# A change to a kernel

A Trainium2 kernel in raw Bass. Each change is traced through the code before it is run; then its result is given, and at the end why.

## The inputs

The reference program's inputs, by name, type and shape:

~~~text
x: float32 [32, 64, 128]
ctx_1024: float32 [32, 64, 128]
L0_xattn_Wq: float32 [128, 128]
L0_xattn_bq: float32 [128]
L0_xattn_Wk: float32 [128, 128]
L0_xattn_bk: float32 [128]
L0_xattn_Wv: float32 [128, 128]
L0_xattn_bv: float32 [128]
L0_xattn_Wo: float32 [128, 128]
L0_xattn_bo: float32 [128]
L0_ffn_w_gate: float32 [128, 8]
L0_ffn_w_g: float32 [8, 128, 176]
L0_ffn_w_u: float32 [8, 128, 176]
L0_ffn_w_d: float32 [8, 176, 128]
L1_xattn_Wq: float32 [128, 128]
L1_xattn_bq: float32 [128]
L1_xattn_Wk: float32 [128, 128]
L1_xattn_bk: float32 [128]
L1_xattn_Wv: float32 [128, 128]
L1_xattn_bv: float32 [128]
L1_xattn_Wo: float32 [128, 128]
L1_xattn_bo: float32 [128]
L1_ffn_gate_w: float32 [128, 8]
L1_ffn_W1: float32 [8, 128, 512]
L1_ffn_b1: float32 [8, 512]
L1_ffn_W2: float32 [8, 512, 128]
L1_ffn_b2: float32 [8, 128]
~~~

## The kernel

This version passes the check below. Parts that the changes do not touch are left out, as marked.

~~~python
import itertools
from contextlib import ExitStack
import numpy as np
import concourse.bass as bass
from concourse import mybir
F32 = mybir.dt.float32
F16 = mybir.dt.float16
BF16 = mybir.dt.bfloat16
U32 = mybir.dt.uint32
ALU = mybir.AluOpType
ACT = mybir.ActivationFunctionType
AX = mybir.AxisListType
P = 128
SEQ = 64
PER_TILE = P // SEQ
D = 128
HEADS = 16
HD = D // HEADS
PAIRS = HEADS // 2
QUADS = 4
# ... lines 21 to 26 stand in the diff
HID0 = EXPERTS * M0
STEPS0 = HID0 // P
STEPS1 = M1 // P
# ... lines 30 to 32 left out
G = 4
# ... lines 34 to 37 left out
SLOTS = 2048
ST = 256
# ... lines 40 to 43 left out
LOADS = 4
# ... lines 45 to 49 left out
def positive_wait(eng, sem, value):
    if not isinstance(value, int) or value > 0:
        eng.wait_ge(sem, value)
def build(nc, a, out):
    tokens = a["x"].shape[0] * a["x"].shape[1]
    TILES = tokens // P
    GROUPS = TILES // G
    GT = G * P
    with ExitStack() as ctx:
        def sb(name, shape, dt):
            return ctx.enter_context(nc.sbuf_tensor(name, shape, dt))
        def sems(names, suffix=""):
            return {n: ctx.enter_context(nc.semaphore(n + suffix)) for n in names.split()}
        x = sb("x_res", [P, TILES, D], F32)
        mv = sb("mean_var", [P, TILES, 2], F32)
        rstd = sb("rstd", [P, TILES], F32)
        mv_now = sb("mv_now", [P, 2 * G, 2], F32)
        act_warm = sb("act_warm", [P, 2], F32)
        zero_eps = sb("zero_eps", [P, 2], F32)
# ... lines 69 to 73 left out
        ident16 = sb("ident16", [P, P], F16)
        iota8 = sb("iota8", [P, EXPERTS], F32)
        expert_rows = sb("expert_rows", [P, HID0], F16)
# ... lines 77 to 82 stand in the diff
        bias16 = sb("bias16", [P, 6], F32)
        bv_cols = sb("bv_cols", [P, 2, 2, 64], F16)
        bias_sum = sb("bias_sum", [33, 2, P], F32)
        bias_raw = sb("bias_raw", [33, 2, P], F32)
        bias_hi = sb("bias_hi", [33, 2, P], F16)
        bias_rows = sb("bias_rows", [P, 2, P], F16)
# ... lines 89 to 93 left out
        gate_w = sb("gate_w", [P, 2, 2, EXPERTS], F16)
        b2_rows = sb("b2_rows", [P, EXPERTS, D], F16)
        before16 = sb("before16", [P, P], F16)
        every16 = sb("every16", [P, P], F16)
# ... lines 98 to 109 left out
        keys = sb("keys", [P, 2, QUAD, tokens], F16)
        q_T = sb("q_T", [P, 2, tokens], F16)
        vals_flat = sb("vals", [P, 2 * TILES * PER_TILE * PAIRS * 2 * VW], F16)
        vals = vals_flat[:, :].rearrange("p (i t b a h v) -> p i t b a h v", i=2, t=TILES, b=PER_TILE, a=PAIRS, h=2)
# ... lines 114 to 176 left out
        comb16 = carve([TILES, P], F16)
# ... lines 178 to 194 left out
        own, to_now = (carve([2, 2], F32) for n in range(2))
# ... lines 196 to 198 left out
        xs_T = fx[:, 1, :].bitcast(F16).rearrange("p (m i k) -> p m i k", m=2, i=2)
        hid1 = area[:, 2048:6144].bitcast(F16).rearrange("p (n i k) -> p n i k", n=8, i=2)
        ys = [part[:, n, :, :] for part in (area[:, 6144:7168].rearrange("p (n h d) -> p n h d", n=4, h=2),
                                            fx[:, 2:4, :].rearrange("p g (m h d) -> p (g m) h d", m=2, h=2)) for n in range(4)]
        ps = ctx.enter_context(nc.psum_tensor("ps", [P, 8, 512], F32))
        half_bank = [ps[:, b, :].bitcast(F16) for b in range(8)]
        m_bank = ps[:, 7, 2 * P:2 * P + P // 2].bitcast(BF16)
# ... lines 206 to 212 stand in the diff
        F = [sems("xh xt_ps xt_hi lg_ps lg top idx ex pr up act hi lo down "
                  + ("gu xd xt_lo oh cb c16 ct_ps ct_a ct_d res t1 gt", "sa a16 rk_ps rk bs place tbl b1_ps b1 slots_ps xs_hi xs_lo gate y "
                     "tok nm wq sc ld0 ld1 ld2 ld3 so0 so1 so2 so3 so4 so5 so6 so7 sum0 sum1 sum2 sum3 add")[l], f"_f{l}") for l in range(2)]
# ... lines 216 to 229 left out
        x_dram = a["x"].rearrange("b s d -> (b s) d").rearrange("(t p) d -> p t d", p=P)
# ... lines 231 to 236 left out
            return next((p for p, (t0, t1) in enumerate(SORT_PARTS) if t == t1 + 2), None)
        def part_ranked(t):
# ... lines 239 to 249 stand in the diff
            sp.dma_start(ident[:, :], a["ident"]).then_inc(s["ids"], 16)
            def load_weights(l):
                for n in range(4 * l, 4 * l + 4):
                    sp.dma_start(w_raw[:, n, :], a[W_NAMES[n]]).then_inc((s["ld_w0"], s["ld_w1"])[l], 16)
            load_weights(0)
# ... lines 255 to 262 stand in the diff
                sp.wait_ge(KV["k_lo"], GROUPS * l + n1)
                if l == 1:
                    sp.wait_ge(A["s_ps"], TILES)
                for n in range(QUADS):
                    for j in range(QUAD):
                        rows = slice(32 * n + HD * j, 32 * n + HD * j + HD)
                        sp.dma_start(keys[rows, :, j, r], k_T[rows, :, r]).then_inc((KV["kd0"], KV["kd1"])[part], 16)
            sp.wait_ge(s["ones"], 1)
            sp.dma_start(two_rows[:, :], a["two_rows"]).then_inc(s["ld_s"], 16)
            for n, name in enumerate(["L0_xattn_bo", "L1_xattn_bo"]):
                for r in (0, 32):
                    sp.dma_start(bias_raw[r:r + 1, n, :], a[name].rearrange("(o p) -> o p", o=1)).then_inc(s["ld_s"], 16)
            sp.dma_start(gate_raw[:, 0, :], a["L0_ffn_w_gate"]).then_inc(s["ld_s"], 16)
# ... lines 276 to 283 stand in the diff
            for dst, name in ((iota8, "iota8"), (expert_rows, "expert_rows"), (table, "table"), (before16, "before16"), (filler_rows, "filler")):
                sp.dma_start(dst[:, :], a[name]).then_inc(s["init"], 16)
            def load_chunk(c):
                sp.dma_start(w_stage[:, c % 2, :].rearrange("p (a b) -> p a b", b=chunks[c].shape[2]),
# ... lines 288 to 293 stand in the diff
                r = slice(EXPERTS * SLOTS // FILLS * n, EXPERTS * SLOTS // FILLS * (n + 1))
                sp.dma_start(sorted_rows[r, :].rearrange("(p m r) w -> p m (r w)", p=P, m=2), filler).then_inc(s["init"], 16)
# ... lines 296 to 309 left out
            rows = [sp.value_load(row_i[0:1, j:j + 1], min_val=0, max_val=EXPERTS * SLOTS) for j in range(LOADS)]
            sp.wait_ge(q["sa"], 2 * 16 * EARLY)
            for j in range(MT):
# ... lines 313 to 315 left out
                if j >= LOADS:
                    sp.wait_ge(q["slots_ps"], j - LOADS + 1)
                    sp.wait_ge(q["gate"], j - LOADS + 1)
                    rows.append(sp.value_load(row_i[0:1, j:j + 1], min_val=0, max_val=EXPERTS * SLOTS))
                row = rows[j]
                sp.dma_start(slots32[:, j % LOADS, :, :].bitcast(U32), sorted_rows[bass.ds(row, ST), :].rearrange("(p h) w -> p h w", h=2)).then_inc(LD[j % LOADS], 16)
# ... lines 322 to 326 left out
            for g in range(GROUPS):
                for h in range(2):
                    t0 = G * g + 2 * h
                    sp.wait_ge(q["add"], (G + 2) * g + G + h + 1)
                    sp.dma_start(out_dram[:, t0:t0 + 2, :], x[:, t0:t0 + 2, :]).then_inc(s["out_d"], 16)
# ... lines 332 to 346 stand in the diff
                nc.scalar.activation(k_T[:, 0, g * GT:(g + 1) * GT], ps[:, 2 + g % 2, :], ACT.Identity,
# ... lines 348 to 356 stand in the diff
                positive_wait(act, KV["q_ps"], n - 1)
                nc.scalar.activation(xT32[:, g % 2, :], ps[:, 6, :], ACT.Copy).then_inc(KV["xt"], 1)
            def queries_high(l, g):
                n = GROUPS * l + g
                act.wait_ge(KV["q_ps"], n + 1)
                nc.scalar.activation(q_T[:, 0, g * GT:(g + 1) * GT], ps[:, 7, :], ACT.Identity,
                                     bias=bias16[:, 3 * l:3 * l + 1]).then_inc(KV["q_hi"], 1)
            def split_high(n):
                c, r = n // 4, slice(n % 4 * HID0 // 4, (n % 4 + 1) * HID0 // 4)
                act.wait_ge(s["ch0_in"], 16 * 3)
                nc.scalar.activation(w_out[c][:, 0, r], w_stage0[c][:, r], ACT.Copy, scale=WSCALE).then_inc(s["ch_hi"], 1)
# ... lines 368 to 467 left out
            def experts1():
# ... lines 469 to 513 left out
                for g in range(GROUPS):
                    act.wait_ge(SUM[g], 32)
                    for t in range(G * g, G * g + G):
                        nc.scalar.activation(sums[:, 1, t, :], sums[:, 1, t, :], ACT.Copy, scale=prob[:, t, 1:2]).then_inc(q["wq"], 1)
            weights_high(0)
            act.wait_ge(s["col_ps"], 1)
# ... lines 520 to 526 stand in the diff
            context_high(0)
            context_high(1)
            for g in range(GROUPS):
# ... lines 530 to 553 left out
            attention(1)
            sort_rows()
            experts1()
# ... lines 557 to 579 stand in the diff
                    row_normalise(0, t)
            def attention(l):
                q = A
                def step(t):
                    T = TILES * l + t
                    if l == 1 and alive(t - 2):
                        j = t - 2
                        pool.wait_ge(s["ag"], j + 3 * TILES + 1)
                        nc.gpsimd.tensor_tensor(rstd[:, j:j + 1], mv[:, j, 1:2], minus_half[:, 0:1], ALU.pow).then_inc(s["rs"], 1)
                    if l == 0 and alive(t - 2):
                        j = t - 2
# ... lines 591 to 598 stand in the diff
                        positive_wait(pool, q["mt_ps"], T + 2)
                        m4 = mx[:, v, :].rearrange("p (n j) -> p n j", n=QUADS)
                        m_hi, m_lo = (m_cols[:, v, :].rearrange("p (n c j) -> p n c j", n=QUADS, j=QUAD)[:, :, c, :] for c in range(2))
                        nc.gpsimd.tensor_copy(m_hi, m4).then_inc(q["mh"], 1)
                        pool.wait_ge(q["mh"], T + 4)
                        nc.gpsimd.tensor_tensor(m_lo, m4, m_hi, ALU.subtract).then_inc(q["ml"], 1)
                    if alive(t + 1):
# ... lines 606 to 608 left out
                        nc.gpsimd.tensor_tensor(pT[:, (t + 1) % 2, 1, 4:8, :].rearrange("p a b -> p (a b)"), p_f[:, (t + 1) % 2, :],
                                                pT[:, (t + 1) % 2, 0, 4:8, :].rearrange("p a b -> p (a b)"), ALU.subtract).then_inc(q["p_lop"], 1)
# ... lines 611 to 615 left out
            def scatter(t):
# ... lines 617 to 620 left out
                pool.wait_ge(q["xh"], t + 1)
                for c in range(2):
                    nc.gpsimd.indirect_dma_start(out=sorted_rows, out_offset=bass.IndirectOffsetOnAxis(ap=place[:, t, c:c + 1], axis=0),
                                                 in_=rows32[:, t, :].bitcast(U32), in_offset=None).then_inc(q["sa"] if t < EARLY else q["sc"], 16)
            def output_bias_rows():
                pool.wait_ge(s["rs"], 2 * TILES)
# ... lines 627 to 637 stand in the diff
            for n in range(N0):
                pool.wait_ge(q["hi"], n + 1)
                nc.gpsimd.tensor_tensor(hid[:, n % 4, 1, :], gated[:, n % 4, :], hid[:, n % 4, 0, :],
                                        ALU.subtract).then_inc(q["lo"], 1)
# ... lines 642 to 655 left out
            for j in range(MT):
                pool.wait_ge(q["gate"], j + 1)
                pool.wait_ge(q["y"], j + 1)
                for h in range(2):
                    nc.gpsimd.indirect_dma_start(out=expert_sums, out_offset=bass.IndirectOffsetOnAxis(ap=to_row[:, j, h:h + 1], axis=0),
                                                 in_=ys[j % OUTS][:, h, :], in_offset=None).then_inc(SO[j % OUTS], 16)
        @block.vector
        def _(dve):
            def spread(t, slot):
                nc.vector.bn_stats(stats[:, slot, :], x[:, t, :]).then_inc(s["st"], 1)
            def mean_var(slot):
                nc.vector.bn_aggr(mv_now[:, slot, :], stats[:, slot, :]).then_inc(s["agg"], 1)
            nc.vector.memset(col_raw[:, :], 0.0).then_inc(s["ones"], 1)
            nc.vector.memset(zero_eps[:, 0:1], 0.0)
            nc.vector.memset(wait_carrier[:, :], 0.0).then_inc(s["ones"], 1)
            nc.vector.memset(zero_eps[:, 1:2], EPS).then_inc(s["ones"], 1)
            nc.vector.memset(bias_rows[:, :, :], 0.0).then_inc(s["ones"], 1)
# ... lines 673 to 684 stand in the diff
                dve.wait_ge(s["bv"], 2)
                for l in range(2):
                    nc.vector.tensor_tensor(bv_cols[:, l, 1, 0:64:32], bias16[:, 3 * l + 2:3 * l + 3].broadcast_to([P, 2]), bv_cols[:, l, 0, 0:64:32],
                                            ALU.subtract).then_inc(s["bv"], 1)
            def output_bias():
                dve.wait_ge(s["bo_ps"], 1)
                for r in (0, 32):
                    nc.vector.scalar_tensor_tensor(bias_sum[r:r + 1, :, :], bias_raw[r:r + 1, :, :], ASCALE ** 2,
                                                   ps[r:r + 1, 6, 0:2 * P].rearrange("p (l d) -> p l d", l=2), ALU.mult, ALU.add).then_inc(s["bo"], 1)
# ... lines 694 to 697 left out
                nc.vector.tensor_tensor(bias_rows[32:33, :, :], bias_sum[32:33, :, :], bias_hi[32:33, :, :], ALU.subtract).then_inc(s["bo"], 1)
            def group_statistics(g):
                dve.wait_ge((s["ld_x0"], s["ld_x1"], s["ld_x2"], s["ld_x3"])[g], 16)
                positive_wait(dve, s["agg"], G * (g - 1))
# ... lines 702 to 713 stand in the diff
                nc.vector.tensor_copy(ident16[:, :], ident[:, :])
                nc.vector.tensor_copy(identb[:, :], ident[:, :]).then_inc(s["ones"], 1)
            def small_operands():
                nc.vector.tensor_scalar(gate_w[:, 0, 0, :], gate_raw[:, 0, :], WSCALE, None, ALU.mult).then_inc(s["small_hi"], 1)
                dve.wait_ge(s["small_hi"], 1)
                nc.vector.scalar_tensor_tensor(gate_w[:, 0, 1, :], gate_raw[:, 0, :], WSCALE, gate_w[:, 0, 0, :],
                                               ALU.mult, ALU.subtract).then_inc(s["small_lo"], 1)
            def keys_low(l, g):
                dve.wait_ge(KV["k_hi"], GROUPS * l + g + 1)
                r = slice(g * GT, (g + 1) * GT)
# ... lines 724 to 733 stand in the diff
                nc.vector.scalar_tensor_tensor(q_T[:, 1, r], ps[:, 7, :], bias16[:, 3 * l:3 * l + 1], q_T[:, 0, r],
                                               ALU.add, ALU.subtract).then_inc(KV["q_lo"], 1)
            def attention(l):
# ... lines 737 to 739 left out
                def statistics(t):
                    dve.wait_ge(q["res"], TILES * l + t + 1)
# ... lines 742 to 748 stand in the diff
                    if l == 1:
                        dve.wait_ge(s["agg"], t + 3 * TILES + 1)
                        nc.vector.tensor_scalar(mv[:, t, 1:2], mv_now[:, t % 2, 1:2], EPS, None, ALU.add).then_inc(s["ag"], 1)
                def row_shift(t):
                    dve.wait_ge(s["rs"], t + 3 * TILES + 1)
                    nc.vector.scalar_tensor_tensor(shift[:, t:t + 1], mv_now[:, t % 2, 0:1], -1.0, rstd[:, t:t + 1],
                                                   ALU.mult, ALU.mult).then_inc(F[1]["nm"], 1)
                def step(t):
# ... lines 757 to 765 left out
                    if alive(t - 1):
# ... lines 767 to 771 left out
                        for b in range(PER_TILE):
                            rows = slice(64 * b, 64 * b + 64)
# ... lines 774 to 960 left out
            def routing(l):
# ... lines 962 to 988 left out
                nc.vector.tensor_tensor(comb, one_hot[:, 0, :, :], one_hot[:, 1, :, :], ALU.add).then_inc(q["cb"], 1)
                dve.wait_ge(q["cb"], 1)
                nc.vector.tensor_copy(comb16[:, :, HI_ROW:HI_ROW + EXPERTS], comb).then_inc(q["c16"], 1)
                dve.wait_ge(q["c16"], 1)
                nc.vector.tensor_tensor(comb16[:, :, LO_ROW:LO_ROW + EXPERTS], comb, comb16[:, :, HI_ROW:HI_ROW + EXPERTS],
                                        ALU.subtract).then_inc(q["c16"], 1)
                activated(0)
                dve.wait_ge(q["ct_ps"], 1)
                nc.vector.tensor_copy(combT[:, 0:tokens // 2], half_bank[6]).then_inc(q["ct_d"], 1)
            def activated(n):
                q = F[0]
                dve.wait_ge(q["act"], n + 1)
                nc.vector.scalar_tensor_tensor(act_f[:, n % 4, :], ps[:, 2 + n % 2, :], 1 / WSCALE, act_f[:, n % 4, :],
# ... lines 1002 to 1009 stand in the diff
                nc.vector.tensor_scalar(logits[:, t0:t1, :], ps[:, part_bank[p], 0:(t1 - t0) * EXPERTS].rearrange("p (t e) -> p t e", e=EXPERTS),
                                        1 / WSCALE, None, ALU.mult).then_inc(q["lg"], 1)
# ... lines 1012 to 1022 left out
            def experts0():
                q = F[0]
                nc.vector.memset(wait_carrier[:, :], 0.0).then_inc(q["res"], 1)
                for n in range(N0):
# ... lines 1027 to 1032 left out
                    for h in range(2):
                        if (n - h) % K0 in CHUNK_STEPS:
# ... lines 1035 to 1037 left out
                            nc.vector.scalar_tensor_tensor(w12[:, 1, c, r], w_stage[:, c % 2, r], WSCALE, w12[:, 0, c, r],
                                                           ALU.mult, ALU.subtract).then_inc(s["ch_lo"], 1)
                    if n > STEPS0 and (n - 4) % STEPS0 == 0:
                        residual0(n // STEPS0 - 1)
            def residual0(g):
                q = F[0]
                dve.wait_ge(q["down"], STEPS0 * (g + 1))
                nc.vector.scalar_tensor_tensor(
                    x[:, G * g:G * g + G, :].rearrange("p t d -> p (t d)"), ps[:, 6 + g % 2, :], 1 / WSCALE,
                    x[:, G * g:G * g + G, :].rearrange("p t d -> p (t d)"), ALU.mult, ALU.add).then_inc(q["res"], 1)
                n = 2 * TILES + G * g
                dve.wait_ge(q["res"], g + 2)
                dve.wait_ge(s["agg"], n)
# ... lines 1051 to 1057 stand in the diff
                q = F[1]
                def arrive(j):
                    m = j % LOADS
                    dve.wait_ge(q["xs_hi"], j + 1)
                    nc.vector.tensor_tensor(xs_T[:, j % 2, 1, :], ps[:, 4 + j % 2, 0:ST], xs_T[:, j % 2, 0, :], ALU.subtract).then_inc(q["xs_lo"], 1)
                    dve.wait_ge(LD[m], 16 * (j // LOADS + 1))
                    nc.vector.tensor_scalar(own[:, j % 2, :], slots32[:, m, :, D], tile_e[:, j:j + 1], -float(SLOTS), ALU.is_equal, ALU.mult).then_inc(q["rk"], 1)
                    dve.wait_ge(q["rk"], next(rank_steps))
                    nc.vector.tensor_tensor(to_now[:, j % 2, :], own[:, j % 2, :], slots32[:, m, :, D + 2], ALU.add).then_inc(q["rk"], 1)
# ... lines 1067 to 1076 left out
                        nc.vector.tensor_copy(hid1[:, n % 8, 0, :], act_f[:, n % 4, :]).then_inc(q["hi"], 1)
                        dve.wait_ge(q["hi"], n + 1)
                        nc.vector.tensor_tensor(hid1[:, n % 8, 1, :], act_f[:, n % 4, :], hid1[:, n % 8, 0, :], ALU.subtract).then_inc(q["lo"], 1)
# ... lines 1080 to 1086 left out
                for g in range(GROUPS):
                    dve.wait_ge(SUM[g], 32)
                    for t in range(G * g, G * g + G):
                        nc.vector.scalar_tensor_tensor(x[:, t, :], sums[:, 0, t, :], prob[:, t, 0:1], x[:, t, :], ALU.mult, ALU.add).then_inc(q["add"], 1)
                    for h in range(2):
                        t0 = G * g + 2 * h
                        dve.wait_ge(q["add"], (G + 2) * g + G + h)
                        dve.wait_ge(q["wq"], t0 + 2)
                        nc.vector.tensor_tensor(x[:, t0:t0 + 2, :], x[:, t0:t0 + 2, :], sums[:, 1, t0:t0 + 2, :], ALU.add).then_inc(q["add"], 1)
            def context_low(g):
# ... lines 1097 to 1118 stand in the diff
            weights_low(1)
            attention(0)
            routing(0)
# ... lines 1122 to 1136 left out
        def _(pe):
# ... lines 1138 to 1142 left out
            def transpose_weights(l):
                pe.wait_ge((s["ld_w0"], s["ld_w1"])[l], 16 * 4)
                for n in range(4):
                    mm = pe.transpose(ps[:, 6, n * P:(n + 1) * P], w_raw[:, 4 * l + n, :], ident[:, :])
                mm.then_inc(s["wt_ps"], 1)
            def W(l, which):
                n = 4 * l + "qkvo".index(which)
                return wT[:, 0, n, :], wT[:, 1, n, :]
            def transpose_context(g):
                pe.wait_ge((s["ld_c0"], s["ld_c1"], s["ld_c2"], s["ld_c3"])[g], 16)
                positive_wait(pe, s["ct_lo"], g - 1)
                for n in range(G):
# ... lines 1155 to 1161 stand in the diff
                    pe.wait_ge(F[0]["gt"], N0 - 1 + g)
# ... lines 1163 to 1177 stand in the diff
                n = GROUPS * l + g
                pe.wait_ge(KV["xh"], TILES * l + G * g + G)
                positive_wait(pe, KV["xt"], n)
                for k in range(G):
                    mm = pe.transpose(ps[:, 6, k * P:(k + 1) * P], fx[:, row_slot(l, g), k * P:(k + 1) * P], ident[:, :])
                mm.then_inc(KV["xt_ps"], 1)
            def project_queries(l, g):
                n = GROUPS * l + g
                pe.wait_ge(KV["xt"], n + 1)
# ... lines 1187 to 1193 stand in the diff
                mm.then_inc(s["bo_ps"], 1)
# ... lines 1195 to 1201 stand in the diff
                    if alive(t + 1):
# ... lines 1203 to 1209 stand in the diff
                                mm = pe.transpose(ps[:, 4 + h, n * P:(n + 1) * P], probs[:, (t + 1) % 2, c:c + P], ident[:, :])
                            mm.then_inc(q["p_ps"], 1)
# ... lines 1212 to 1265 left out
                    if alive(t):
# ... lines 1267 to 1274 left out
                        for n in range(PAIRS):
                            w = PER_TILE * 2 * VW
                            mm = three(ps[:, 6, n * w:(n + 1) * w].rearrange("p (b v) -> p b v", b=PER_TILE), (pT[:, t % 2, 0, n, :], pT[:, t % 2, 1, n, :]),
                                       [vals[:, i, t, :, n, :, :].rearrange("p b h v -> p b (h v)") for i in range(2)])
                        mm.then_inc(q["o_ps"], 1)
                def scores(t, v, odd):
                    for first, i in ((0, 0), (0, 1), (2, 0), (0, 2), (2, 1), (2, 2)):
                        n = first + odd
                        rows = slice(32 * n, 32 * n + 32)
                        qi, ki = ((0, 0), (0, 1), (1, 0))[i]
                        for b in range(PER_TILE):
                            tok = slice(P * t + SEQ * b, P * t + SEQ * b + SEQ)
                            mm = pe.matmul(ps[64 * b:64 * b + 64, 2 * v + n // 2, HALF // 2 * odd:HALF // 2 * (odd + 1)].rearrange("p (j k) -> p j k", j=QUAD),
# ... lines 1288 to 1301 left out
            def sort_step(t):
                q = F[1]
                i = part_ranked(t)
                if i is not None:
# ... lines 1306 to 1312 left out
                    for j in range(t0, t1):
                        mm = pe.matmul(ps[:, 7, 384:392], every16[:, :], chosen16[:, j, :], start=(j == t0), stop=(j == t1 - 1))
# ... lines 1315 to 1327 left out
            def turn_part(l, p):
# ... lines 1329 to 1336 left out
                for t in range(t0, t1):
# ... lines 1338 to 1341 left out
                    mm = pe.transpose(ps[:, part_bank[p], (t - t0) * P:(t - t0 + 1) * P], rows_now[t // G][:, t % G * P:(t % G + 1) * P], ident[:, :])
                mm.then_inc(q["xt_ps"], 1)
            def part_logits(l, p):
# ... lines 1345 to 1348 left out
                for t in range(t0, t1):
                    r = slice(t * P, (t + 1) * P)
                    mm = three(ps[:, part_bank[p], (t - t0) * EXPERTS:(t - t0 + 1) * EXPERTS], (xTa[:, 0, r], xTa[:, 1, r]),
                               (gate_w[:, l, 0, :], gate_w[:, l, 1, :]))
                mm.then_inc(q["lg_ps"], 1)
            def routing(l):
# ... lines 1355 to 1364 left out
                for t in range(TILES):
                    c = (t % 8) * P
                    mm = pe.transpose(half_bank[6 + t // 8][:, c:c + P], comb16[:, t, :], ident16[:, :])
                    if t % 8 == 7:
                        mm.then_inc(q["ct_ps"], 1)
            def down(dst, h, w, first, last):
                for t in range(G):
                    r = slice(t * P, (t + 1) * P)
                    mm = three(dst[:, r], (h[:, 0, r], h[:, 1, r]), w, start=first and t == 0, stop=last, skip_group_check=True)
# ... lines 1374 to 1407 left out
            def experts1():
                q = F[1]
                def turn(j):
                    pe.wait_ge(LD[j % LOADS], 16 * (j // LOADS + 1))
                    positive_wait(pe, q["xs_lo"], j - 1)
                    for h in range(2):
                        mm = pe.transpose(ps[:, 4 + j % 2, h * P:(h + 1) * P], slots32[:, j % LOADS, h, 0:D], ident[:, :])
                    mm.then_inc(q["slots_ps"], 1)
                def first_biases(part):
                    t0, t1 = ((0, MT0), (MT0, MT))[part]
                    pe.wait_ge(q["tbl"], 3 * part + 3)
                    for f in range(STEPS1):
                        c = ST + f * (t1 - t0)
                        mm = pe.matmul(ps[:, (3, 6)[part], c:c + t1 - t0], b1_rows[:, f * P:(f + 1) * P], own_e[0:EXPERTS, t0:t1], start=True, stop=True)
                    mm.then_inc(q["b1_ps"], 1)
                def up(j, e):
                    pe.wait_ge(q["xs_lo"], j + 1)
                    for u in range(2):
                        n = 2 * j + u
                        positive_wait(pe, q["act"], 2 * (n - 3))
                        for f2 in range(2):
                            f = 2 * u + f2
                            fs = slice(f * P, (f + 1) * P)
                            mm = three(ps[:, n % 4, f2 * ST:(f2 + 1) * ST], (w1[:, 0, e, fs], w1[:, 1, e, fs]),
                                       (xs_T[:, j % 2, 0, :], xs_T[:, j % 2, 1, :]))
                        mm.then_inc(q["up"], 1)
                def down(j, e):
# ... lines 1435 to 1440 left out
                    for f in range(STEPS1):
# ... lines 1442 to 1445 left out
                        for h in range(2):
                            r = slice((2 * (f % 2) + h) * P, (2 * (f % 2) + h + 1) * P)
                            mm = three(dst[h], (hid1[:, n % 8, 0, r], hid1[:, n % 8, 1, r]), w,
# ... lines 1449 to 1502 left out
def constants():
    rows = np.zeros((P, HID0), np.float16)
    for r in (HI_ROW, LO_ROW):
        rows[r + np.arange(HID0) // M0, np.arange(HID0)] = 1
    two = np.zeros((P, P), np.float16)
    two[[0, 32]] = 1
# ... lines 1509 to 1521 left out
    earlier = (lane < np.arange(P)[None, :]).astype(np.float16)
# ... lines 1523 to 1539 left out
~~~

## The check

Each version is built for the chip and then run in the instruction-level simulator with its race detector on. The run must end, and the outputs must be finite and agree with the reference within bounds. A version can fail by a data race, a semaphore race, a deadlock, NaN or inf, wrong values, a read of memory that it has not written, or a refusal by the build. The simulator fills memory that was never written with NaN and refuses most reads of bytes that still belong to an earlier tile. The race detector takes semaphore waits and drains, with what follows from them, as order. Queue order serves between TensorE's matmuls and transposes, except in the row-tile case below; on another engine it does not order a compute instruction's write after an earlier compute instruction's read, whatever the distance. It also counts as data races, when nothing orders them, two engines on one PSUM bank and 32-partition quadrant, reads included; two matmuls from different row tiles of one tiling mode into one bank and quadrant; and two Pool instructions in which different Q7 cores both read or both write the same 16 partitions, the cores being counted from each operand's start partition. A wait on an engine's compute instruction covers its earlier compute instructions. Most reads of SBUF or PSUM bytes last written under another tensor's name are refused, padding included.

## Change 1, to the kernel above

~~~diff
--- before.py
+++ after.py
@@ -21,6 +21,7 @@
 QUAD = HEADS // QUADS
 HALF = HEADS * SEQ // 2
 VW = HD + 1
+WV_PAD = 2 * (P + HD)
 EXPERTS = 8
 M0 = 176
 M1 = 512
@@ -77,6 +78,7 @@
         two_rows = sb("two_rows", [P, P], F16)
         w_raw = sb("w_raw", [P, 8, P], F32)
         wT = sb("wT", [P, 2, 8, P], F16)
+        wv_flat = [w_raw[:, 4 * l:4 * l + 4, :].rearrange("p n d -> p (n d)")[:, 64:64 + 2 * WV_PAD // 2].bitcast(F16) for l in range(2)]
         col_raw = sb("col_raw", [P, P], F32)
         cols = sb("cols", [P, P], F32)
         N_B1 = EXPERTS * STEPS1
@@ -206,7 +208,7 @@
         PARTS = ((0, 4), (4, 8), (8, 12), (12, 15), (15, 16))
         part_bank = (0, 1, 2, 3, 5)
         POOL_ROWS = 15
-        s = sems("ld_x0 ld_x1 ld_x2 ld_x3 ld_c0 ld_c1 ld_c2 ld_c3 ld_w0 ld_w1 ld_k ld_s col_ps cols ids ones wt_ps wt_hi wt_lo ct_ps ct_hi ct_lo "
+        s = sems("ld_x0 ld_x1 ld_x2 ld_x3 ld_c0 ld_c1 ld_c2 ld_c3 ld_w0 ld_w1 ld_k ld_s col_ps cols ids ones wt_ps wt_hi wt_lo ct_ps ct_hi ct_lo ng "
                  "small_hi small_lo zero st agg ag rs out_d ch0_in ch_in0 ch_in1 ch_hi ch_lo init bv bo_ps bo b2")
         KV = sems("k_ps k_hi k_lo v_ps v_hi v_lo kd0 kd1 xh xt_ps xt q_ps q_hi q_lo", "_kv")
         A = sems("s_half s_ps mx mh ml mt_ps mt fold ex p_ps p_hi p_f p_lo p_lop o_ps rd on ot_ps ot y_ps res", "_a")
@@ -239,11 +241,14 @@
             return part_chosen(t - 1)
         def row_slot(l, g):
             return g if l else g % 2
-        def value_parts(j, h2):
-            rows = slice(64 * h2, 64 * h2 + 64)
-            f = ps[rows, 4 + j % 2, :].rearrange("p (s a h v) -> p s a h v", s=4, h=2, v=HD)[:, :, :, h2, :]
-            hi, lo = (vals[rows, c, 2 * j:2 * j + 2, :, :, h2, 0:HD].rearrange("p t b a v -> p (t b) a v") for c in range(2))
+        def value_parts(j):
+            f = ps[:, 4 + j % 2, :].rearrange("p (s v) -> p s v", v=HD)
+            hi, lo = (vals[:, c, 2 * j:2 * j + 2, :, :, :, 0:HD].rearrange("p t b a h v -> p (t b a h) v") for c in range(2))
             return hi, lo, f
+        def value_weights(l, i):
+            own = wv_flat[l][:, WV_PAD * i:WV_PAD * (i + 1)].rearrange("p (h c) -> p h c", h=2)[:, :, 0:P]
+            return own.rearrange("p h (a w) -> p h a w", a=PAIRS)[:, :, :, 0:HD], wT[:, i, 4 * l + 2, :].rearrange("p (a h v) -> p h a v", h=2, v=HD)
+        key_words = keys[:, :, :, :].rearrange("p i j k -> p (i j k)").bitcast(F32).rearrange("p (c k) -> p c k", c=2 * QUAD)
         block = ctx.enter_context(nc.Block())
         @block.sync
         def _(sp):
@@ -255,8 +260,6 @@
             for g in range(GROUPS):
                 sp.dma_start(ctx_raw[:, G * g:G * (g + 1), :], c_dram[:, G * g:G * (g + 1), :]).then_inc(
                     (s["ld_c0"], s["ld_c1"], s["ld_c2"], s["ld_c3"])[g], 16)
-            for g in range(GROUPS):
-                sp.dma_start(x[:, G * g:G * (g + 1), :], x_dram[:, G * g:G * (g + 1), :]).then_inc((s["ld_x0"], s["ld_x1"], s["ld_x2"], s["ld_x3"])[g], 16)
             def place_keys(l, part):
                 n0, n1 = ((0, 1), (1, GROUPS))[part]
                 r = slice(GT * n0, GT * n1)
@@ -276,8 +279,7 @@
             sp.dma_start(gate_raw[:, 1, :], a["L1_ffn_gate_w"]).then_inc(s["ld_s"], 16)
             sp.dma_start(ones_raw, a["minus_ones"]).then_inc(s["ld_s"], 16)
             load_weights(1)
-            sp.wait_ge(s["zero"], 4)
-            sp.wait_ge(s["ones"], 5)
+            sp.wait_ge(s["zero"], 5)
             place_keys(0, 0)
             for c in range(3):
                 sp.dma_start(w_stage0[c].rearrange("p (a b) -> p a b", b=w_in[c].shape[2]), w_in[c]).then_inc(s["ch0_in"], 16)
@@ -288,6 +290,7 @@
                              chunks[c]).then_inc((s["ch_in0"], s["ch_in1"])[c % 2], 16)
             load_chunk(0)
             load_chunk(1)
+            sp.wait_ge(s["zero"], 6)
             place_keys(0, 1)
             sp.wait_ge(s["init"], 16 * 5)
             for n in range(FILLS):
@@ -332,15 +335,27 @@
             sp.wait_ge(s["out_d"], 16 * 2 * GROUPS)
         @block.scalar
         def _(act):
+            def load_rows(g):
+                act.dma_start(x[:, G * g:G * (g + 1), :], x_dram[:, G * g:G * (g + 1), :]).then_inc((s["ld_x0"], s["ld_x1"], s["ld_x2"], s["ld_x3"])[g], 16)
+            load_rows(0)
             act.wait_ge(s["ones"], 1)
             for n, name in enumerate(["L0_xattn_bq", "L0_xattn_bk", "L0_xattn_bv", "L1_xattn_bq", "L1_xattn_bk", "L1_xattn_bv"]):
                 act.dma_start(col_raw[N_B1 + n:N_B1 + n + 1, :], a[name].rearrange("(o p) -> o p", o=1)).then_inc(s["ld_k"], 16)
+            for g in range(1, GROUPS):
+                load_rows(g)
             def weights_high(l):
                 act.wait_ge(s["wt_ps"], l + 1)
                 nc.scalar.activation(wq32[:, l, :], ps[:, 6, 0:P], ACT.Copy, scale=ASCALE).then_inc(s["wt_hi"], 1)
                 nc.scalar.activation(wo32[:, l, :], ps[:, 6, 3 * P:4 * P], ACT.Copy, scale=ASCALE).then_inc(s["wt_hi"], 1)
                 nc.scalar.activation(wT[:, 0, 4 * l + 1:4 * l + 4, :], ps[:, 6, P:4 * P].rearrange("p (a b) -> p a b", a=3),
                                      ACT.Copy, scale=ASCALE).then_inc(s["wt_hi"], 1)
+                act.wait_ge(s["wt_hi"], 4 * l + 3)
+                if l == 0:
+                    act.wait_ge(s["zero"], 2)
+                else:
+                    act.wait_ge(s["zero"], 7)
+                own, turned = value_weights(l, 0)
+                nc.scalar.activation(own, turned, ACT.Copy).then_inc(s["wt_hi"], 1)
             def keys_high(l, g):
                 n = GROUPS * l + g
                 act.wait_ge(KV["k_ps"], n + 1)
@@ -348,9 +363,8 @@
                                      bias=bias16[:, 3 * l + 1:3 * l + 2]).then_inc(KV["k_hi"], 1)
             def values_high(l, j):
                 act.wait_ge(KV["v_ps"], 2 * GROUPS * l + j + 1)
-                for h2 in range(2):
-                    hi, lo, f = value_parts(j, h2)
-                    nc.scalar.activation(hi, f, ACT.Copy).then_inc(KV["v_hi"], 1)
+                hi, lo, f = value_parts(j)
+                nc.scalar.activation(hi, f, ACT.Copy).then_inc(KV["v_hi"], 1)
             def turned_queries(l, g):
                 n = GROUPS * l + g
                 act.wait_ge(KV["xt_ps"], n + 1)
@@ -520,7 +534,6 @@
             nc.scalar.activation(cols[:, :], ps[:, 5, 0:P], ACT.Copy)
             nc.scalar.activation(bias16[:, :], ps[:, 5, N_B1:N_B1 + 6], ACT.Copy, scale=ASCALE).then_inc(s["cols"], 1)
             act.wait_ge(s["cols"], 1)
-            act.wait_ge(s["zero"], 3)
             def context_high(g):
                 act.wait_ge(s["ct_ps"], g + 1)
                 nc.scalar.activation(ctx_T[:, 0, g * GT:(g + 1) * GT], ps[:, g % 2, :], ACT.Copy).then_inc(s["ct_hi"], 1)
@@ -557,23 +570,31 @@
         @block.gpsimd
         def _(pool):
             nc.gpsimd.memset(minus_half[:, :], -0.5).then_inc(s["zero"], 1)
-            nc.gpsimd.memset(vals_flat[:, :].bitcast(F32), 0.0).then_inc(s["zero"], 1)
+            pool.wait_ge(s["wt_ps"], 1)
+            nc.gpsimd.memset(wv_flat[0].bitcast(F32), 0.0).then_inc(s["zero"], 1)
+            nc.gpsimd.memset(vals[:, :, :, :, :, :, HD:VW].rearrange("p i t b a h o -> p (i t b a h) o"), 0.0).then_inc(s["zero"], 1)
             nc.gpsimd.memset(bv_cols[:, :, :, :].rearrange("p l i c -> p (l i c)").bitcast(F32), 0.0).then_inc(s["zero"], 1)
-            nc.gpsimd.memset(keys[:, 1, :, :].rearrange("p j k -> p (j k)").bitcast(F32), 0.0).then_inc(s["zero"], 1)
-            nc.gpsimd.memset(comb16.rearrange("p t c -> p (t c)").bitcast(F32), 0.0).then_inc(s["zero"], 1)
-            nc.gpsimd.memset(every16[:, :], 1.0).then_inc(s["zero"], 1)
-            nc.gpsimd.memset(b2_rows[:, :, :].rearrange("p e d -> p (e d)").bitcast(F32), 0.0).then_inc(s["zero"], 1)
+            nc.gpsimd.memset(key_words[:, :, 0:GT // 2], 0.0).then_inc(s["zero"], 1)
+            def later_zeros():
+                nc.gpsimd.memset(key_words[:, :, GT // 2:tokens // 2], 0.0).then_inc(s["zero"], 1)
+                pool.wait_ge(s["wt_ps"], 2)
+                nc.gpsimd.memset(wv_flat[1].bitcast(F32), 0.0).then_inc(s["zero"], 1)
+                nc.gpsimd.memset(comb16.rearrange("p t c -> p (t c)").bitcast(F32), 0.0).then_inc(s["zero"], 1)
+                nc.gpsimd.memset(every16[:, :], 1.0).then_inc(s["zero"], 1)
+                nc.gpsimd.memset(b2_rows[:, :, :].rearrange("p e d -> p (e d)").bitcast(F32), 0.0).then_inc(s["zero"], 1)
             def rstds(t, width, n, slot=0):
                 pool.wait_ge(s["agg"], n + width)
-                nc.gpsimd.tensor_tensor(mv[:, bass.ds(t, width), :], mv_now[:, slot:slot + width, :],
-                                        zero_eps[:, :].unsqueeze(1).broadcast_to([P, width, 2]), ALU.add).then_inc(s["ag"], width)
+                nc.gpsimd.tensor_tensor(mv[:, bass.ds(t, width), 1:2], mv_now[:, slot:slot + width, 1:2],
+                                        zero_eps[:, 1:2].unsqueeze(1).broadcast_to([P, width, 1]), ALU.add).then_inc(s["ag"], width)
                 pool.wait_ge(s["ag"], n + width)
                 nc.gpsimd.tensor_tensor(rstd[:, bass.ds(t, width)], mv[:, bass.ds(t, width), 1:2].rearrange("p a o -> p (a o)"),
                                         minus_half[:, 0:1].broadcast_to([P, width]), ALU.pow).then_inc(s["rs"], width)
+                nc.gpsimd.tensor_scalar(mv[:, bass.ds(t, width), 0:1], mv_now[:, slot:slot + width, 0:1], -1.0, 0.0, ALU.mult, ALU.add).then_inc(s["ng"], width)
             def row_normalise(l, t):
                 pool.wait_ge(s["rs"], 2 * l * TILES + G * (t // G + 1))
+                pool.wait_ge(s["ng"], 2 * l * TILES + G * (t // G + 1))
                 nc.gpsimd.tensor_scalar(fx[:, row_slot(l, t // G), (t % G) * P:(t % G + 1) * P], x[:, t, :], mv[:, t, 0:1], rstd[:, t:t + 1],
-                                        ALU.subtract, ALU.mult).then_inc(KV["xh"], 1)
+                                        ALU.add, ALU.mult).then_inc(KV["xh"], 1)
             def queries_normalise(g):
                 positive_wait(pool, KV["xt_ps"], g - 1)
                 for t in range(G * g, G * g + G):
@@ -591,8 +612,9 @@
                         rstds(j, 1, j + TILES, j % 2)
                         if j < POOL_ROWS:
                             pool.wait_ge(s["rs"], j + (2 * l + 1) * TILES + 1)
+                            pool.wait_ge(s["ng"], j + (2 * l + 1) * TILES + 1)
                             nc.gpsimd.tensor_scalar(rows_now[j // G][:, j % G * P:(j % G + 1) * P], x[:, j, :], mv[:, j, 0:1], rstd[:, j:j + 1],
-                                                    ALU.subtract, ALU.mult).then_inc(F[l]["xh"], 1)
+                                                    ALU.add, ALU.mult).then_inc(F[l]["xh"], 1)
                     if alive(t + 3):
                         v = (t + 3) % 2
                         pool.wait_ge(q["mx"], 2 * T + 8)
@@ -627,11 +649,12 @@
                 pool.wait_ge(s["b2"], 34)
                 nc.gpsimd.tensor_tensor(b2_rows[32:33, :, :], b2_raw[32:33, :, :], b2_hi[32:33, :, :], ALU.subtract).then_inc(s["b2"], 1)
                 pool.wait_ge(s["b2"], 35)
-            pool.wait_ge(s["zero"], 4)
+            pool.wait_ge(s["zero"], 5)
             pool.wait_ge(s["ones"], 2)
             for g in range(GROUPS):
                 rstds(G * g, G, G * g, g % 2 * G)
                 queries_normalise(g)
+            later_zeros()
             attention(0)
             output_bias_rows()
             q = F[0]
@@ -673,12 +696,18 @@
             dve.wait_ge(s["ones"], 4)
             nc.vector.memset(m_cols[:, 0, :], 0.0)
             nc.vector.memset(m_cols[:, 1, :], 0.0)
-            nc.vector.memset(keys[:, 0, :, :].rearrange("p j k -> p (j k)").bitcast(F32), 0.0).then_inc(s["ones"], 1)
             def weights_low(l):
-                dve.wait_ge(s["wt_hi"], 3 * l + 3)
+                dve.wait_ge(s["wt_hi"], 4 * l + 3)
                 nc.vector.scalar_tensor_tensor(wT[:, 1, 4 * l + 1:4 * l + 4, :].rearrange("p a b -> p (a b)"), ps[:, 6, P:4 * P], ASCALE,
                                                wT[:, 0, 4 * l + 1:4 * l + 4, :].rearrange("p a b -> p (a b)"),
                                                ALU.mult, ALU.subtract).then_inc(s["wt_lo"], 1)
+                dve.wait_ge(s["wt_lo"], 2 * l + 1)
+                if l == 0:
+                    dve.wait_ge(s["zero"], 2)
+                else:
+                    dve.wait_ge(s["zero"], 7)
+                own, turned = value_weights(l, 1)
+                nc.vector.tensor_copy(own, turned).then_inc(s["wt_lo"], 1)
             def value_bias_columns():
                 for l in range(2):
                     nc.vector.tensor_copy(bv_cols[:, l, 0, 0:64:32], bias16[:, 3 * l + 2:3 * l + 3].broadcast_to([P, 2])).then_inc(s["bv"], 1)
@@ -702,12 +731,11 @@
                 for t in range(G):
                     spread(G * g + t, g % 2 * G + t)
                 dve.wait_ge(s["st"], G * g + G)
-                positive_wait(dve, s["ag"], G * (g - 1))
+                positive_wait(dve, s["ng"], G * (g - 1))
                 for t in range(G):
                     mean_var(g % 2 * G + t)
-            weights_low(0)
             def constant_parts():
-                dve.wait_ge(s["zero"], 2)
+                dve.wait_ge(s["zero"], 3)
                 for h2 in range(2):
                     r = slice(64 * h2, 64 * h2 + 64)
                     nc.vector.memset(vals[r, 0, :, :, :, h2, HD:VW].rearrange("p t b a o -> p (t b a) o"), 1.0).then_inc(s["ones"], 1)
@@ -724,10 +752,9 @@
                 nc.vector.scalar_tensor_tensor(k_T[:, 1, r], ps[:, 2 + g % 2, :], bias16[:, 3 * l + 1:3 * l + 2], k_T[:, 0, r],
                                                ALU.add, ALU.subtract).then_inc(KV["k_lo"], 1)
             def values_low(l, j):
-                for h2 in range(2):
-                    dve.wait_ge(KV["v_hi"], 4 * GROUPS * l + 2 * j + h2 + 1)
-                    hi, lo, f = value_parts(j, h2)
-                    nc.vector.tensor_tensor(lo, f, hi, ALU.subtract).then_inc(KV["v_lo"], 1)
+                dve.wait_ge(KV["v_hi"], 2 * GROUPS * l + j + 1)
+                hi, lo, f = value_parts(j)
+                nc.vector.tensor_tensor(lo, f, hi, ALU.subtract).then_inc(KV["v_lo"], 1)
             def queries_low(l, g):
                 dve.wait_ge(KV["q_hi"], GROUPS * l + g + 1)
                 r = slice(g * GT, (g + 1) * GT)
@@ -742,7 +769,9 @@
                     positive_wait(dve, s["agg"], t + ((2 * l + 1) * TILES - 1))
                     spread(t, t % 2)
                     dve.wait_ge(s["st"], t + (2 * l + 1) * TILES + 1)
-                    positive_wait(dve, s["ag"], t + ((2 * l + 1) * TILES - 1))
+                    positive_wait(dve, s["ng"], min(t + ((2 * l + 1) * TILES - 1), 3 * TILES))
+                    if l == 1:
+                        positive_wait(dve, s["ag"], t + (3 * TILES - 1))
                     if l == 1:
                         positive_wait(dve, F[1]["nm"], t - 1)
                     mean_var(t % 2)
@@ -1002,8 +1031,9 @@
                                                ALU.mult, ALU.mult).then_inc(q["t1"], 1)
             def normalise(l, t):
                 dve.wait_ge(s["rs"], t + (1 + (2 * l + 1) * TILES))
+                dve.wait_ge(s["ng"], t + (1 + (2 * l + 1) * TILES))
                 nc.vector.tensor_scalar(rows_now[t // G][:, t % G * P:(t % G + 1) * P], x[:, t, :], mv[:, t, 0:1], rstd[:, t:t + 1],
-                                        ALU.subtract, ALU.mult).then_inc(F[l]["xd"], 1)
+                                        ALU.add, ALU.mult).then_inc(F[l]["xd"], 1)
             def rank(q, p):
                 t0, t1 = PARTS[p]
                 dve.wait_ge(q["lg_ps"], p + 1)
@@ -1051,7 +1081,7 @@
                 for t in range(G):
                     spread(G * g + t, t)
                 dve.wait_ge(s["st"], n + G)
-                dve.wait_ge(s["ag"], n)
+                dve.wait_ge(s["ng"], n)
                 for t in range(G):
                     mean_var(t)
             def experts1():
@@ -1097,22 +1127,23 @@
                 dve.wait_ge(s["ct_hi"], g + 1)
                 r = slice(g * GT, (g + 1) * GT)
                 nc.vector.tensor_tensor(ctx_T[:, 1, r], ps[:, g % 2, :], ctx_T[:, 0, r], ALU.subtract).then_inc(s["ct_lo"], 1)
+            group_statistics(0)
+            weights_low(0)
             context_low(0)
+            group_statistics(1)
             context_low(1)
-            group_statistics(0)
-            group_statistics(1)
             dve.wait_ge(s["cols"], 1)
             for g in range(GROUPS):
                 keys_low(0, g)
                 values_low(0, 2 * g)
                 values_low(0, 2 * g + 1)
-                if g == 0:
-                    value_bias_columns()
-                    constant_parts()
                 if g + 2 < GROUPS:
                     group_statistics(g + 2)
                     context_low(g + 2)
                 if g == 2:
+                    value_bias_columns()
+                    constant_parts()
+                if g == 3:
                     dve.wait_ge(s["ld_s"], 16 * (1 + 4 + 2 + 1))
                     nc.vector.tensor_copy(minus_ones[:, :], ones_raw).then_inc(s["ones"], 1)
                 queries_low(0, g)
@@ -1155,7 +1186,8 @@
                     mm = pe.transpose(ps[:, g % 2, n * P:(n + 1) * P], ctx_raw[:, G * g + n, :], ident[:, :])
                 mm.then_inc(s["ct_ps"], 1)
             def project_keys(l, g):
-                pe.wait_ge(s["wt_lo"], l + 1)
+                pe.wait_ge(s["wt_lo"], 2 * l + 2)
+                pe.wait_ge(s["wt_hi"], 4 * l + 4)
                 pe.wait_ge(s["ct_lo"], g + 1)
                 positive_wait(pe, KV["k_lo"], GROUPS * l + g - 1)
                 if l == 1 and g < 2:
@@ -1163,15 +1195,15 @@
                 r = slice(g * GT, (g + 1) * GT)
                 three(ps[:, 2 + g % 2, :], W(l, "k"), (ctx_T[:, 0, r], ctx_T[:, 1, r])).then_inc(KV["k_ps"], 1)
             def project_values(l, j):
-                wv = W(l, "v")
-                positive_wait(pe, KV["v_lo"], 4 * GROUPS * l + 2 * j - 2)
+                wv = [[wv_flat[l][:, WV_PAD * i + P * h2:WV_PAD * i + P * h2 + P] for h2 in range(2)] for i in range(2)]
+                positive_wait(pe, KV["v_lo"], 2 * GROUPS * l + j - 1)
                 if l == 0 and j == 1:
                     pe.wait_ge(s["cols"], 1)
                 for n in range(4):
                     c = [ctx_T[:, i, (4 * j + n) * SEQ:(4 * j + n + 1) * SEQ] for i in range(2)]
                     for ci, wi in ((0, 0), (0, 1), (1, 0)):
                         for h2 in range(2):
-                            mm = pe.matmul(ps[64 * h2:64 * h2 + 64, 4 + j % 2, n * P:(n + 1) * P], c[ci], wv[wi],
+                            mm = pe.matmul(ps[64 * h2:64 * h2 + 64, 4 + j % 2, n * P:(n + 1) * P], c[ci], wv[wi][h2],
                                            start=(ci + wi == 0), stop=(ci == 1))
                 mm.then_inc(KV["v_ps"], 1)
             def turn_queries(l, g):
@@ -1187,7 +1219,7 @@
                 positive_wait(pe, KV["q_lo"], n)
                 pe.matmul(ps[:, 7, :], wq32[:, l, :], xT32[:, g % 2, :], start=True, stop=True).then_inc(KV["q_ps"], 1)
             def output_bias():
-                pe.wait_ge(s["wt_lo"], 2)
+                pe.wait_ge(s["wt_lo"], 4)
                 pe.wait_ge(s["bv"], 4)
                 for l in range(2):
                     mm = three(ps[0:64, 6, l * P:(l + 1) * P], (bv_cols[:, l, 0, :], bv_cols[:, l, 1, :]), W(l, "o"))
@@ -1195,7 +1227,7 @@
             def attention(l):
                 q = A
                 if l == 0:
-                    pe.wait_ge(s["ones"], 9)
+                    pe.wait_ge(s["ones"], 8)
                 pe.wait_ge(KV["q_lo"], GROUPS * (l + 1))
                 def step(t):
                     T = TILES * l + t
@@ -1203,7 +1235,7 @@
                         for h in range(2):
                             pe.wait_ge(q["ex"], 2 * T + 3 + h)
                             if l == 1 and t == -1:
-                                pe.wait_ge(KV["v_lo"], 4 * GROUPS * 2)
+                                pe.wait_ge(KV["v_lo"], 2 * GROUPS * 2)
                             positive_wait(pe, (q["p_lo"], q["p_f"])[h], T + 1)
                             for n in range(4):
                                 c = (4 * h + n) * P
~~~

### Trace

1. Hunks in order.
- `WV_PAD` = 272. `wv_flat[l]` is an fp16 view of 272 fp32 words inside `w_raw`. New semaphore `ng`.
- `value_parts(j)` covers all 128 partitions. `value_weights` and `key_words` are new.
- SP: the x loads leave, `zero` waits become 5 and 6, the `ones` 5 wait goes.
- ACT: takes the x loads; `weights_high` gains a fourth copy; `values_high` makes one increment per j; the `zero` 3 wait goes.
- Pool: memsets reordered, `later_zeros` added; `rstds` writes a negated mean and increments `ng`; the normalisations add; the start wait becomes `zero` 5.
- DVE: `keys[:, 0]` memset removed; `weights_low` gains a copy; `ag` waits become `ng`; the main sequence is reordered.
- PE: new counts on `wt_lo`, `wt_hi`, `v_lo`, `ones`; value matmuls read `wv_flat`.

2. Sizes. `F[1]` has `sum0` to `sum3` and `PARTS` ends at 16, so TILES = 16, GROUPS = 4, tokens = 2048, GT = 512.

3. `wv_flat` layout. It spans words 64 to 336 of the 512 in `w_raw[:, 4l:4l+4]`, 544 halves. Part i is 272 wide, as h = 2 blocks of 136. `own` takes columns 0:128 of each block, 8 pairs of width 16, first 8 of each. For h = 0 pair a lands at 16a..16a+8. For h = 1 it lands at 136+16a. The PE window for h2 = 1 is columns 128:256 of the part, so h = 1 data sits at window offset 8+16a..16+16a. Column 128:136 is zero padding. For h2 = 0 the odd head columns are zero. PSUM then holds the true value where h equals h2 and zero elsewhere, which the old zero fill gave. The last element, 136+119 = 255, lies within the window. The bytes stay under the name `w_raw`.

4. `value_parts`: `f` is [128, 64, 8]; `hi` is (t 2, b 2, a 8, h 2) = 64 rows of 8 with step 9. PSUM column n·128 + a·16 + h·8 + v with n = 2t+b matches. Shapes agree.

5. `zero` counts: minus_half 1, `wv_flat[0]` 2, vals column 3, `bv_cols` 4, keys first part 5, keys rest 6, `wv_flat[1]` 7, comb16 8, every16 9, b2_rows 10. `key_words` rows hold 1024 words; 0:256 words are tokens 0:512, the range of `place_keys(0, 0)`, waited with 5. Part 1 waits 6. Both fit. `constant_parts` waits 3, ordering its ones after the column zeroing.

6. Does Pool overwrite `w_raw` before the PE has read it? `pool.wait_ge(s["wt_ps"], 1)` and `, 2)` precede each memset, and the transposes waited on `ld_w`. ACT and DVE wait `zero` 2 or 7 before their copies into disjoint parts i = 0 and 1. That closes it.

7. `wt_hi` now gives 4 per layer: waits 4l+3 and 4l+4 give 3, 4, 7, 8. `wt_lo` gives 2 per layer: 1, 2, 3, 4. `output_bias` waits 4. The call of `transpose_weights(1)`, and what precedes it on bank 6, is left out.

8. Cycle through `zero` 7? Pool reaches `later_zeros` after `queries_normalise(3)`, which waits `xt_ps` 2 and `agg` 16. DVE produces `agg` 16 in trip g = 1. DVE `weights_low(1)` comes after the g loop, so it blocks nothing earlier. The place of ACT's `weights_high(1)` is left out. It follows `wt_ps` 2; if it stands before `turned_queries(0, 0)`, `xt_ps` 2 needs `xt` 1 and would stall. The printed lines do not fix this. SP waits `zero` 6 before `place_keys(0, 1)`; `load_weights(1)` is issued earlier, so `wt_ps` 2 is not held by it.

9. `ones` counts: four early memsets give 4, `constant_parts` adds 2+1 = 7 at g = 2, `minus_ones` makes 8 at g = 3. The old total was 9 with the keys memset; the PE now waits 8. It agrees. The `m_cols` memsets are covered by later DVE increments.

10. Removed ACT wait `zero` 3 covered the vals fill (2) and `bv_cols` (3). ACT now writes only columns 0:8 of vals, disjoint from Pool's column 8. `value_bias_columns` writes `bv_cols` on DVE at g = 2, needing `zero` 4. Chain: Pool waits `zero` 5, runs `rstds(0)`, increments `ng`; `group_statistics(2)` at trip 0 waits `ng` G·1 = 4. So DVE is ordered after `zero` 5 before g = 2.

11. `ng` counts: `rstds` adds width each call: 16 at start, 32 after attention 0, 48 after the layer-1 groups if `rstds` serves them as `rs` requires. `row_normalise` waits the same value as `rs`. `statistics` at l = 1 waits min(t+47, 48): t = 0 gives 47, t ≥ 1 gives 48. If the last increment is width 4, 44 jumps to 48. The old code waited `ag` t+47 in the same way, and one Pool stream increments `ng`, so only that instruction can meet 47. `residual0` waits `ng` 32+4g, reachable. `normalise(0, 15)` waits 32. The call of `normalise` for l = 1 would need `ng` above 48; layer 1 uses `row_shift` and `nm`, and the calls are left out.

12. Does the new mean write overtake an earlier read of `mv[:, t, 0]`? In attention 0, `rstds(j, 1, j+16, j%2)` writes `mv[:, j, 0]`, last read by `row_normalise(0, j)` on Pool with increment `KV["xh"]`. Pool first waits `agg` j+17, which follows `res`, hence PE attention after `q_lo` 4, hence `turn_queries` waiting `xh` 16. Ordered. For layer-1 `rstds`, `agg` follows `residual0`, after the experts that consumed the normalised rows. Ordered. The read of `mv_now[.., 0]` is covered by the same `agg` wait, and the next `mean_var` on that slot waits `ng`: t+15 for slot t−2, whose `ng` count is (t−2)+17 = t+15.

13. Pool neighbours. The `ALU.pow` instruction and the negation follow each other with no wait. The first reads `mv[..,1]` and `minus_half`, the second reads `mv_now[..,0]` and writes `mv[..,0]`. All operands start at partition 0 over 128 partitions, so each core keeps its 16. No shared bytes. The back-to-back memsets are likewise full-width. A one-column fp16 strided memset in SBUF is element-aligned.

14. `v_hi`/`v_lo`: one each per j, 8 per layer. PE at j waits `v_lo` 8l+j−1, the release of bank 4+j%2 by j−2. ACT reads the bank, DVE reads it after `v_hi`, so no two engines overlap. For l = 1 the overwrite order of vals rests on unchanged lines; final wait 16 matches.

15. DVE reorder: `group_statistics(0)` waits only `ld_x0`, now ACT's first DMA; ACT may issue DMAs. `pool.wait_ge(s["ones"], 2)` is unchanged and the `agg` wait also covers `zero_eps`. Readers of comb16, every16 and b2_rows follow Pool's later increments in attention 0; their explicit `zero` waits, if any, are left out and lower values stay reachable. The b2 DMA into `b2_rows`, if such exists, is not printed.

16. Weighing. Every printed count agrees and no printed access is unordered. Open points lie in omitted lines: the position of `weights_high(1)` and the users of the delayed zero fills. The riskiest new access is the reuse of `w_raw` as `wv_flat`, closed by `pool.wait_ge(s["wt_ps"], 2)` and the `zero` 7 waits. The version is expected to pass.

Verdict before the run: it passes the check (chance of passing: 66 in 100).

### Result

The version failed with a data race.

~~~text
RaceCondition: Serialization hazard (Pool instruction with Q7 core 2 reading SBUF partitions 32-47 then Pool instruction with Q7 core 0 reading SBUF partitions 32-47): the earlier instruction is Pool instruction #154 and engine Pool is only synchronized with Pool instructions through #153 when the current instruction issues; two Q7 cores both reading, or both writing, the same 16 SBUF partitions at the same time can corrupt data and hang the Pool engine (seen on trn2 hardware). Make the Pool engine wait for the earlier instruction's completion before it issues the current one.
Earlier instruction:
I-2403 :  PL TensorScalarPtr out=[dt.float32@mean_var_set+30:[[32, 128], [1, 1]]] in=[dt.float32@mv_now_set+2:[[16, 128], [1, 1]], -1, 0] op0=AluOpType.mult reverse0=False op1=AluOpType.add reverse1=False apply_transpose=False is_tensor_scalar_addr=False is_scalar_tensor_tensor=False is_tensor_tensor_scan=False negate_second_output=False  update:S[ng]++1
Current instruction:
I-2406 :  PL TensorTensor wait:S[b2]>=34 out=[dt.float16@b2_rows_set+32768:[[1024, 1], [1, 1024]]] in=[dt.float32@q_T_set+65536:[[2048, 1], [1, 1024]], dt.float16@q_T_set+133120:[[4096, 1], [1, 1024]]] op=AluOpType.subtract  update:S[b2]++1
~~~

## Trying a fix

The message names Pool instruction #154, the negation that change 1 added at the end of `rstds`: output `mean_var+30` is tile 15, input `mv_now+2` is slot 1, update `ng`. It starts at partition 0, so core 2 reads partitions 32-47. The later instruction subtracts `b2_raw[32:33]` and `b2_hi[32:33]`. Its operands start at partition 32, so core 0 reads 32-47. `POOL_ROWS` is 15, so tile 15 skips the Pool normalisation and its `ng` wait. `output_bias_rows` waits `rs` 32, which covers the pow, #153, formerly the last `rstds` instruction; the added negation follows it. One repair is a wait on that negation: `ng` is 16 + 16 = 32 there. Placing it in `output_bias_rows` holds Pool only there, before the partition-32 instruction. No other printed instruction that starts off partition 0 follows an unwaited negation on Pool.

~~~diff
--- before.py
+++ after.py
@@ -647,4 +647,5 @@
             def output_bias_rows():
                 pool.wait_ge(s["rs"], 2 * TILES)
+                pool.wait_ge(s["ng"], 2 * TILES)
                 pool.wait_ge(s["b2"], 34)
                 nc.gpsimd.tensor_tensor(b2_rows[32:33, :, :], b2_raw[32:33, :, :], b2_hi[32:33, :, :], ALU.subtract).then_inc(s["b2"], 1)
~~~

The sixteenth `ng` increment of `attention(0)` belongs to the negation of tile 15, so `ng` 32 orders it before the subtraction at partition 32. Pool itself has already issued every increment counted, so the wait cannot deadlock, and the next increments come after it in Pool's order. The remaining risk is a second fault that this stop hid, likely in left-out lines that use the delayed zero fills or the second layer's value weights. A pass is more likely than not. Chance of passing: 77 in 100.

The patched version passed the check.

The run confirms the cause and cures the fault: `ng` 32 orders tile 15's negation before the subtraction at partition 32. It was not run on a chip. The new wait holds Pool only at `output_bias_rows`, giving up the overlap of those two instructions, which is the hazard itself; all of change 1 stays. The same wait right after Pool's `attention(0)` call would also serve.

## Why change 1 failed

The check counts Q7 cores from each operand's start partition, so program order on Pool does not separate two cores on the same 16 partitions. Before the change the pow closed `rstds`, and a wait on an engine's compute instruction covers its earlier compute instructions, so the `rs` wait covered all of `rstds`.

The Trainium skill, GPSIMD Engine Reference, agrees that consecutive Pool instructions do not hold the cores apart.

The trace in hindsight. Step 13 stopped short. It paired the negation only with the pow before it, and what it says of that pair is true: "All operands start at partition 0 over 128 partitions, so each core keeps its 16." It did not follow Pool's stream past the negation on the last trip. Step 11 noted "`normalise(0, 15)` waits 32", which puts tile 15 on DVE and leaves Pool without a wait for `ng` 32.

No step visited `output_bias_rows`. Its `rs` wait, `POOL_ROWS = 15` and the subtraction on `[32:33]` are all printed, and the check states how cores are counted.

Step 16's "no printed access is unordered" is therefore false. The `ng` counts of step 11 hold. The stall left open in step 8 does not occur: the patched version keeps that order and ends in the simulator.

To carry over. When an instruction is appended after the one whose semaphore later code waits on, find every wait on that semaphore and check what it no longer covers, above all on the last loop trip. On Pool, follow the stream as far as a wait that covers the appended instruction, and check each instruction on the way that has an operand starting at another partition.
